# A change to a kernel

A Trainium2 kernel in raw Bass. Each change is traced through the code before it is run; then its result is given, and at the end why.

## The inputs

From the reference program:

~~~python
kernel_name = 'mk_sandwich_d1_jaxref_r8_4f4f7a'
_drawn_inputs = setup_inputs
def setup_inputs(seed: int=0):
    np.random.seed(seed)
    _w = jnp.asarray
    def _L0_attn_setup():
        import jax, jax.numpy as jnp
        import numpy as np
        B, S, D = (4, 128, 128)
        H, M = (16, 64)
        HD = D // H
        key = jax.random.key(seed)
        ks = jax.random.split(key, 8)
        return {'query': jax.random.normal(ks[0], (B, S, D), dtype=jnp.float32), 'w_qkv': jax.random.normal(ks[1], (3 * D, D), dtype=jnp.float32) * D ** (-0.5), 'b_qkv': jax.random.normal(ks[2], (3 * D,), dtype=jnp.float32) * 0.02, 'w_out': jax.random.normal(ks[3], (D, D), dtype=jnp.float32) * D ** (-0.5), 'b_out': jax.random.normal(ks[4], (D,), dtype=jnp.float32) * 0.02, 'freq_q': jax.random.normal(ks[5], (H, M, HD), dtype=jnp.float32), 'freq_k': jax.random.normal(ks[6], (H, M, HD), dtype=jnp.float32), 'freq_v': jax.random.normal(ks[7], (H, M, HD), dtype=jnp.float32)}
    _L0_attn_in = _L0_attn_setup()
    def _L0_ffn_setup():
        import jax, jax.numpy as jnp
        import numpy as np
        B, S, H, F, E, K = (2, 128, 128, 256, 8, 2)
        key = jax.random.key(seed)
        ks = jax.random.split(key, 5)
        scale_h = 1.0 / np.sqrt(H)
        scale_f = 1.0 / np.sqrt(F)
        return {'inputs': jax.random.normal(ks[0], (B, S, H), dtype=jnp.float32), 'router_w': jax.random.normal(ks[1], (H, E), dtype=jnp.float32) * scale_h, 'w1': jax.random.normal(ks[2], (E, H, F), dtype=jnp.float32) * scale_h, 'w3': jax.random.normal(ks[3], (E, H, F), dtype=jnp.float32) * scale_h, 'w2': jax.random.normal(ks[4], (E, F, H), dtype=jnp.float32) * scale_f}
    _L0_ffn_in = _L0_ffn_setup()
    _d = {'L0_attn_query': _L0_attn_in['query'], 'L0_attn_w_qkv': _L0_attn_in['w_qkv'], 'L0_attn_b_qkv': _L0_attn_in['b_qkv'], 'L0_attn_w_out': _L0_attn_in['w_out'], 'L0_attn_b_out': _L0_attn_in['b_out'], 'L0_attn_freq_q': _L0_attn_in['freq_q'], 'L0_attn_freq_k': _L0_attn_in['freq_k'], 'L0_attn_freq_v': _L0_attn_in['freq_v'], 'L0_ffn_router_w': _L0_ffn_in['router_w'], 'L0_ffn_w1': _L0_ffn_in['w1'], 'L0_ffn_w3': _L0_ffn_in['w3'], 'L0_ffn_w2': _L0_ffn_in['w2']}
    _x0 = _d['L0_attn_query']
    _d['L0_attn_query'] = jax.random.normal(jax.random.fold_in(jax.random.key(seed), 1), (8, 512, 128), dtype=_x0.dtype)
    del _x0
    return _d
def setup_inputs(seed=0):
    import zlib
    import numpy as np
    out = dict(_drawn_inputs(seed))
    spreads = {}
    factors = {'L0_attn_b_out': 3.857}
    for name, (base, spread) in spreads.items():
        noise = np.random.default_rng([zlib.crc32(name.encode()), seed]).standard_normal(out[name].shape)
        drawn = base * np.exp(spread * noise) if base else spread * noise
        out[name] = jnp.asarray(drawn.astype(out[name].dtype))
    for name, factor in factors.items():
        out[name] = (out[name] * factor).astype(out[name].dtype)
    return out
~~~

## The kernel

This version passes the check below. Parts that the changes do not touch are left out, as marked.

~~~python
from contextlib import ExitStack
import numpy as np
import concourse.bass as bass
from concourse import mybir
ALU = mybir.AluOpType
ACT = mybir.ActivationFunctionType
AX = mybir.AxisListType
F32 = mybir.dt.float32
F32R = mybir.dt.float32r
BF16 = mybir.dt.bfloat16
I32 = mybir.dt.int32
P = 128
B, S, D = 8, 512, 128
H, M, HD = 16, 64, 8
E, F = 8, 256
FC = F // P
EPS = 1e-5
CUT = float(S - M)
TS = S // P
SEQS = 2
NG = B // SEQS
TG = TS * SEQS
NT = NG * TG
STEP = 8
HALF = STEP // 2
AHEAD = 3
BATCHES = ((0, 1), (1, 3), (3, 4))
NB = len(BATCHES)
BT = [(end - first) * TG for first, end in BATCHES]
BTURNS = [-(-(2 * n + E - 1) // STEP) for n in BT]
FIRST = [sum(BTURNS[:r]) for r in range(NB)]
TURNS = sum(BTURNS)
MOST = max(BT)
ET = max(BTURNS) * STEP
RING = 2 * TG
ZT = 4
ZTURNS = BTURNS[0] + 1, BTURNS[0] + 1 + BT[0] // ZT
NTURNS = ZTURNS[1] + 1, ZTURNS[1] + 1 + BT[0] // ZT
LATE = FIRST[2] + 1
PARTS = ((TG, 3 * TG), (3 * TG, NT - 2), (NT - 2, NT))
OUTS = tuple((k, k + ZT) for k in range(0, NT - ZT, ZT)) + ((NT - ZT, NT - 2), (NT - 2, NT))
BIG = 3.0e38
assert STEP % 2 == 0 and NTURNS[1] <= LATE <= TURNS - 1
def at_least(eng, sem, n):
    if isinstance(n, int) and n <= 0:
        return
    eng.wait_ge(sem, n)
def parts(widths):
    at, n = {}, 0
    for name, w in widths:
        at[name] = slice(n, n + w)
        n += w
    return at, n
FRONT, N_FRONT = parts([("ftab", TS * P), ("wqkv", 3 * D), ("ident", P), ("fq", D), ("fk", D), ("fv", D)])
BACK, N_BACK = parts([("ginv", S), ("wout", D), ("rw", E), ("tri", P), ("down", E), ("keep_small", E * TG), ("keep", E * MOST),
                      ("tile", ET * (E - 1))])
BIAS, N_BIAS = parts([("bqkv", 3 * D), ("bout", D)])
def build(nc, x_in, front_in, back_in, bias_in, w13_in, w2_in, out):
    with ExitStack() as ctx:
        ctx.enter_context(nc.allow_low_precision(reason="sums of small whole numbers, kept as integers"))
        def sb(name, shape, dt=F32):
            return ctx.enter_context(nc.sbuf_tensor(name, shape, dt))
        def bank(name):
            return ctx.enter_context(nc.psum_tensor(name, [P, 512], F32))
        def sem(name):
            return ctx.enter_context(nc.semaphore(name))
        front = sb("front", [P, N_FRONT])
        ftab = front[:, FRONT["ftab"]].rearrange("p (t f) -> p t f", t=TS)
        wqkv = front[:, FRONT["wqkv"]]
        ident = front[:, FRONT["ident"]]
        fq, fk, fv = front[:, FRONT["fq"]], front[:, FRONT["fk"]], front[:, FRONT["fv"]]
        back = sb("back", [P, N_BACK])
        ginv = back[:, BACK["ginv"]]
        wout = back[:, BACK["wout"]]
        rw = back[:, BACK["rw"]]
        tri_f = back[:, BACK["tri"]]
        e_down = back[:, BACK["down"]]
        t_keep = {TG: back[:, BACK["keep_small"]], MOST: back[:, BACK["keep"]]}
        j_row = back[:, BACK["tile"]]
        bias = sb("bias", [1, N_BIAS])
        bout = bias[:, BIAS["bout"]]
        bqkv = sb("bqkv", [1, 3 * D])
        tri = sb("tri", [P, P], BF16)
        ones = sb("ones", [P, P], BF16)
        fold = sb("fold", [P, M])
        eps = sb("eps", [P, 1])
        fqk = sb("fqk", [P, D])
        w13 = sb("w13", [P, E * 2 * F])
        w13h = sb("w13h", [P, E * 2 * F], F32R)
        w13l = sb("w13l", [P, E * 2 * F], F32R)
        w2 = sb("w2", [P, E * 2 * F])
        zero = sb("zero", [P, STEP * P])
        x = sb("x", [P, NT, D])
        shift2 = sb("shift2", [P, NT])
        st1 = sb("st1", [P, NT, 6])
        mean1 = sb("mean1", [P, NT])
        dif1 = sb("dif1", [P, NT])
        m2_1 = sb("m2_1", [P, NT])
        sq1 = sb("sq1", [P, NT])
        var1 = sb("var1", [P, NT])
        sd1 = sb("sd1", [P, NT])
        r1 = sb("r1", [P, NT])
        nm1 = sb("nm1", [P, NT])
        xn = sb("xn", [P, TG, D])
        xft = sb("xft", [P, SEQS, P])
        qw = sb("qw", [P, SEQS, D])
        prod = sb("prod", [P, SEQS, D])
        vw = sb("vw", [P, SEQS, D])
        red = sb("red", [P, SEQS * H])
        NH = SEQS * H
        mx = sb("mx", [NH, 1])
        nmx = sb("nmx", [NH, 1])
        ex = sb("ex", [NH, M])
        exs = sb("exs", [NH, 1])
        ex0 = sb("ex0", [NH, 1])
        tot = sb("tot", [NH, 1])
        rtot = sb("rtot", [NH, 1])
        attn = sb("attn", [NH, 2, M])
        of = sb("of", [P, SEQS, D])
        oft = sb("oft", [P, SEQS, P])
        zs = sb("zs", [P, SEQS, D])
        st2 = sb("st2", [P, TG, 6])
        mean2 = sb("mean2", [P, TG])
        dif2 = sb("dif2", [P, TG])
        m2_2 = sb("m2_2", [P, TG])
        sq2 = sb("sq2", [P, TG])
        var2 = sb("var2", [P, TG])
        sd2 = sb("sd2", [P, TG])
        r2 = sb("r2", [P, TG])
        st3 = sb("st3", [P, TG, 6])
        mean3 = sb("mean3", [P, TG])
        dif3 = sb("dif3", [P, TG])
        m2_3 = sb("m2_3", [P, TG])
        sq3 = sb("sq3", [P, TG])
        var3 = sb("var3", [P, TG])
        sd3 = sb("sd3", [P, TG])
        r3 = sb("r3", [P, TG])
        nm3 = sb("nm3", [P, TG])
        xn2 = sb("xn2", [P, NT, D])
        xn2t = sb("xn2t", [P, SEQS, S])
        m1 = sb("m1", [P, TG])
        m2 = sb("m2", [P, TG])
        i1 = sb("i1", [P, TG])
        i2 = sb("i2", [P, TG])
        eq = sb("eq", [P, TG, E])
        eqd = sb("eqd", [P, TG, E])
        oh1 = sb("oh1", [P, MOST, E])
        oh2 = sb("oh2", [P, MOST, E])
        rest = sb("rest", [P, TG, E])
        last_logits = sb("last_logits", [P, TG * E])
        last_sums = sb("last_sums", [P, 2, E * TG])
        gap = sb("gap", [P, NT])
        e2 = sb("e2", [P, NT])
        e2p = sb("e2p", [P, NT])
        wt1 = sb("wt1", [P, NT])
        wt2 = sb("wt2", [P, NT])
        cnt = sb("cnt", [P, E * MOST], BF16)
        inc = sb("inc", [P, E * MOST])
        pos = sb("pos", [P, E * MOST])
        pos2 = sb("pos2", [P, E * MOST])
        up = sb("up", [P, E], I32)
        tiles = sb("tiles", [P, E], I32)
        cum = sb("cum", [P, E])
        base = sb("base", [P, E])
        slot = sb("slot", [P, E * MOST])
        pick1 = sb("pick1", [P, MOST, E])
        pick2 = sb("pick2", [P, MOST, E])
        slots = sb("slots", [P, 2, NT], I32)
        before = sb("before", [1, ET * 7])
        expert = sb("expert", [1, ET])
        columns = sb("columns", [1, TURNS * STEP], I32)
        xe = sb("xe", [P, STEP, D])
        xh = sb("xh", [P, 2, P], F32R)
        xl = sb("xl", [P, 2, P], F32R)
        gate = sb("gate", [P, 2, F])
        hid = sb("hid", [P, 2, F])
        hidt = sb("hidt", [P, 2, F])
        ye = sb("ye", [P, STEP, D])
        ya = sb("ya", [P, RING, D])
        yb = sb("yb", [P, RING, D])
        za = sb("za", [P, NT, D])
        stz = sb("stz", [P, NT, 6])
        meanz = sb("meanz", [P, NT])
        difz = sb("difz", [P, NT])
        m2_z = sb("m2_z", [P, NT])
        sqz = sb("sqz", [P, NT])
        varz = sb("varz", [P, NT])
        var = sb("var", [P, BT[0]])
        rz = sb("rz", [P, NT])
        sdz = sb("sdz", [P, NT])
        cz = sb("cz", [P, NT])
        shift = sb("shift", [P, NT])
        half = sb("half", [P, TG])
        zn = xn2
        pair = [ctx.enter_context(nc.psum_tensor(f"pair{i}", [P, 2, 512], F32)) for i in range(4)]
        pb = [pair[i // 2][:, i % 2, :] for i in range(8)]
        dft_, small, z_, of_t, route_ = pb[0][:, 0:SEQS * P], pb[1], pb[1][:, P:(SEQS + 1) * P], pb[4], pb[5]
        turned3 = pb[4], pb[0]
        qkv, y = pair[1], pair[3]
        xg, yg = ([nc.dram_tensor(f"{name}{r}", [BTURNS[r] * STEP * P, D], F32, kind="Internal").ap()
                   for r in range(NB)] for name in ("xg", "yg"))
        s_held = sem("waits_passed")
        s_x = sem("x_loaded")
        s_front = sem("front_weights_loaded")
        s_back = sem("back_weights_loaded")
        s_bias = sem("biases_loaded")
        s_we = sem("expert_weights_loaded")
        s_const = sem("constants_ready")
        s_halves = sem("exponents_ready")
        s_fqk = sem("filters_multiplied")
        s_w13 = sem("w13_split")
        s_zero = sem("zero_tile_ready")
        s_xgz = sem("slots_zeroed")
        s_st1 = sem("stats1")
        s_half1 = sem("halves_joined1")
        s_sq1 = sem("difference_squared1")
        s_var1 = sem("variance1")
        s_sd1 = sem("deviation1")
        s_r1 = sem("reciprocal1")
        s_nm1 = sem("shift1_ready")
        s_xn = sem("xn_ready")
        s_dft = sem("dft_done")
        s_xft = sem("xft_copied")
        s_qkvp = sem("qkv_done")
        s_qw = sem("q_filtered")
        s_prod = sem("qk_product")
        s_vw = sem("v_filtered")
        s_red = sem("qk_summed")
        s_sc = sem("scores_done")
        s_mx = sem("max_taken")
        s_nmx = sem("max_negated")
        s_ex = sem("exp_done")
        s_tot = sem("sum_done")
        s_rtot = sem("sum_inverted")
        s_attn = sem("attention_ready")
        s_at = sem("attention_turned")
        s_of = sem("of_ready")
        s_oftp = sem("of_turned")
        s_oft = sem("oft_copied")
        s_zp = sem("z_done")
        s_zs = sem("z_biased")
        s_y = sem("y_done")
        s_st2 = sem("stats2")
        s_half2 = sem("halves_joined2")
        s_sq2 = sem("difference_squared2")
        s_var2 = sem("variance2")
        s_sd2 = sem("deviation2")
        s_r2 = sem("reciprocal2")
        s_x1 = sem("x1_ready")
        s_st3 = sem("stats3")
        s_half3 = sem("halves_joined3")
        s_sq3 = sem("difference_squared3")
        s_var3 = sem("variance3")
        s_sd3 = sem("deviation3")
        s_r3 = sem("reciprocal3")
        s_nm3 = sem("shift3_ready")
        s_xn2 = sem("xn2_ready")
        s_xn2p = sem("xn2_turned")
        s_xn2t = sem("xn2t_copied")
        s_lg = sem("logits_done")
        s_top = sem("top2_steps")
        s_cnt = sem("counts_ready")
        s_last = sem("last_batch_copied")
        s_pfx = sem("prefix_done")
        s_rt = sem("route_steps")
        s_slots = sem("slots_ready")
        s_cols = sem("columns_ready")
        s_scat = [sem(f"rows_scattered_{r}") for r in range(NB)]
        s_gap = sem("gaps_ready")
        s_e2 = sem("gap_exp")
        s_wt = sem("weights_of_pairs")
        s_xeA = sem("rows_loaded_a")
        s_xeB = sem("rows_loaded_b")
        s_xt = sem("tile_turned")
        s_xh = sem("tile_high")
        s_xl = sem("tile_low")
        s_gu = sem("gate_up_done")
        s_silu = sem("silu_done")
        s_h = sem("hidden_ready")
        s_ht = sem("hidden_turned")
        s_hc = sem("hidden_copied")
        s_dn = sem("down_done")
        s_ye = sem("tile_out")
        s_stA = sem("tiles_stored_a")
        s_stB = sem("tiles_stored_b")
        s_gat = [sem("pair_gathered_even"), sem("pair_gathered_odd")]
        s_za = sem("first_weighted")
        s_z = sem("sum_ready")
        s_stz = sem("stats_z")
        s_halfz = sem("halves_joined_z")
        s_sqz = sem("difference_squared_z")
        s_sumz = sem("variance_summed_z")
        s_var = sem("variance_z")
        s_rz = sem("rsqrt_z")
        s_rz2 = sem("deviation_z_inverted")
        s_sdz = sem("deviation_z")
        s_cz = sem("shift_z")
        s_zn = sem("z_scaled")
        s_out = sem("out_ready")
        s_stored = sem("out_stored")
        x_dram = x_in.rearrange("(g t p) d -> g p t d", p=P, t=TG)
        out_dram = out.rearrange("(t p) d -> p t d", p=P)
        N_EXP = 2
        TOP, RT = 11, 11
        PREFIX = 7
        ROUTED = 9
        block = ctx.enter_context(nc.Block())
        @block.sync
        def _(sp):
            for g in range(NG):
                at_least(sp, s_x, 16 * g)
                sp.dma_start(x[:, g * TG:(g + 1) * TG, :], x_dram[g]).then_inc(s_x, 16)
            sp.dma_start(w13[:], w13_in).then_inc(s_we, 16)
            sp.dma_start(w2[:].rearrange("p (e n) -> p e n", n=2 * F)[:, :, 0:FC * D],
                         w2_in.rearrange("p (e n) -> p e n", n=FC * D)).then_inc(s_we, 16)
            sp.wait_ge(s_zero, 1)
            for r in range(NB):
                for turn in range(BTURNS[r]):
                    part = xg[r][turn * STEP * P:(turn + 1) * STEP * P, :]
                    sp.dma_start(part.rearrange("(p j) d -> p (j d)", p=P), zero[:]).then_inc(s_xgz, 16)
            def batch_of(turn):
                return max(r for r in range(NB) if FIRST[r] <= turn)
            def tiles_of(dram, turn, half):
                r = batch_of(turn)
                at = ((turn - FIRST[r]) * STEP + half * HALF) * P
                return dram[r][at:at + HALF * P, :].rearrange("(j p) d -> p j d", p=P)
            def load(turn, half):
                if turn in FIRST:
                    r = batch_of(turn)
                    sp.wait_ge(s_scat[r], 16 * 2 * BT[r])
                at_least(sp, s_xt, STEP * (turn - 1) + HALF * (half + 1))
                sp.dma_start(xe[:, half * HALF:(half + 1) * HALF, :], tiles_of(xg, turn, half)).then_inc(
                    (s_xeA, s_xeB)[half], 16)
            def store(turn, half):
                sp.wait_ge(s_ye, STEP * turn + HALF * (half + 1))
                sp.dma_start(tiles_of(yg, turn, half), ye[:, half * HALF:(half + 1) * HALF, :]).then_inc(
                    (s_stA, s_stB)[half], 16)
            def store_out(k):
                first, end = OUTS[k]
                sp.wait_ge(s_out, end)
                sp.dma_start(out_dram[:, first:end, :], x[:, first:end, :]).then_inc(s_stored, 16)
            stored = 0
            load(0, 0)
            load(0, 1)
            for turn in range(TURNS):
                if turn < TURNS - 1:
                    load(turn + 1, 0)
                if turn:
                    store(turn - 1, 1)
                if turn < TURNS - 1:
                    load(turn + 1, 1)
                store(turn, 0)
                if turn > NTURNS[0] and stored < BT[0] // ZT:
                    store_out(stored)
                    stored += 1
            store(TURNS - 1, 1)
            while stored < len(OUTS):
                store_out(stored)
                stored += 1
            sp.wait_ge(s_stored, 16 * len(OUTS))
        @block.gpsimd
        def _(pool):
            nc.gpsimd.memset(zero[:], 0.0).then_inc(s_zero, 1)
            nc.gpsimd.memset(half[:], -0.5).then_inc(s_halves, 1)
            pool.wait_ge(s_we, 16 * N_EXP)
            nc.gpsimd.tensor_copy(w13h[:], w13[:]).then_inc(s_w13, 1)
            pool.wait_ge(s_w13, 1)
            nc.gpsimd.tensor_tensor(w13l[:], w13[:], w13h[:].bitcast(F32), ALU.subtract).then_inc(s_w13, 1)
            def scatter(r, t):
                k = BATCHES[r][0] * TG + t
                for i in range(2):
                    pool.indirect_dma_start(
                        out=xg[r], out_offset=bass.IndirectOffsetOnAxis(ap=slots[:, i, k:k + 1], axis=0),
                        in_=xn2[:, k, :], in_offset=None).then_inc(s_scat[r], 16)
            pool.wait_ge(s_xgz, 16 * TURNS)
            for r in range(NB):
                pool.wait_ge(s_slots, 2 * (r + 1))
                pool.wait_ge(s_xn2, BATCHES[r][1] * TG)
                for t in range(BT[r]):
                    scatter(r, t)
            pool.wait_ge(s_halves, 1)
            def gather(k, r):
                at_least(pool, s_z, k - RING + 1)
                at_least(pool, s_gat[k % 2], 32 * (k // 2))
                for i, y_ in enumerate((ya, yb)):
                    pool.indirect_dma_start(
                        out=y_[:, k % RING, :], out_offset=None, in_=yg[r],
                        in_offset=bass.IndirectOffsetOnAxis(ap=slots[:, i, k:k + 1], axis=0),
                    ).then_inc(s_gat[k % 2], 16)
            for r in range(NB):
                pool.wait_ge(s_stA, 16 * (FIRST[r] + BTURNS[r]))
                pool.wait_ge(s_stB, 16 * (FIRST[r] + BTURNS[r]))
                for k in range(BATCHES[r][0] * TG, BATCHES[r][1] * TG):
                    gather(k, r)
                if r == 0:
                    pool.wait_ge(s_var, 1)
                    nc.gpsimd.tensor_tensor(rz[:, 0:BT[0]], var[:, 0:BT[0]], half[:], ALU.pow).then_inc(s_rz, 1)
        @block.scalar
        def _(act):
            act.dma_start(front[:], front_in).then_inc(s_front, 16)
            act.dma_start(bias[:], bias_in).then_inc(s_bias, 16)
            act.dma_start(back[:], back_in).then_inc(s_back, 16)
            act.wait_ge(s_const, 1)
            def deviations1(part, n):
                act.wait_ge(s_var1, n)
                nc.scalar.activation(sd1[:, part], var1[:, part], ACT.Sqrt, bias=eps[:], scale=1.0 / D).then_inc(s_sd1, 1)
            def norm1(f, first, end):
                act.wait_ge(s_nm1, (1, 2, 2, 3)[f])
                for t in range(first, end):
                    n = f * TG + t
                    nc.scalar.activation(xn[:, t, :], x[:, n, :], ACT.Identity, bias=nm1[:, n:n + 1],
                                         scale=r1[:, n:n + 1]).then_inc(s_xn, 1)
            def step(f, m, b):
                if f is not None:
                    act.wait_ge(s_dft, f + 1)
                    nc.scalar.activation(xft[:], dft_, ACT.Copy).then_inc(s_xft, 1)
                if f == 1:
                    deviations1(slice(3 * TG, NT), 3)
                if b is not None:
                    act.wait_ge(s_nm3, b + 1)
                    for t in range(TG):
                        n = b * TG + t
                        nc.scalar.activation(xn2[:, n, :], x[:, n, :], ACT.Identity, bias=nm3[:, t:t + 1],
                                             scale=r3[:, t:t + 1]).then_inc(s_xn2, 1)
                if m is not None:
                    act.wait_ge(s_var2, m + 1)
                    nc.scalar.activation(sd2[:], var2[:], ACT.Sqrt, bias=eps[:], scale=1.0 / D).then_inc(s_sd2, 1)
                if b == NG - 1:
                    act.wait_ge(s_gap, NG - 1)
                    nc.scalar.activation(e2[:, 0:NT - TG], gap[:, 0:NT - TG], ACT.Exp, scale=-1.0).then_inc(s_e2, 1)
                if b is not None:
                    for q in range(SEQS):
                        act.wait_ge(s_xn2p, SEQS * b + q + 1)
                        nc.scalar.activation(xn2t[:, q, :], turned3[q], ACT.Copy).then_inc(s_xn2t, 1)
                if f is not None and 0 < f < NG - 1:
                    norm1(f + 1, 0, TS)
                if f is not None:
                    act.wait_ge(s_nmx, f + 1)
                    nc.scalar.activation(ex[:], small[0:NH, 0:M], ACT.Exp, bias=nmx[:], accum_out=exs[:]).then_inc(s_ex, 1)
                    nc.scalar.activation(ex0[:], nmx[:], ACT.Exp).then_inc(s_ex, 1)
                if f is not None and f + 1 < NG:
                    norm1(f + 1, TS if f else 0, TG)
                if m is not None:
                    act.wait_ge(s_var3, m + 1)
                    nc.scalar.activation(sd3[:], var3[:], ACT.Sqrt, bias=eps[:], scale=1.0 / D).then_inc(s_sd3, 1)
                if f is not None:
                    act.wait_ge(s_oftp, f + 1)
                    nc.scalar.activation(oft[:], of_t[:, 0:SEQS * P], ACT.Copy).then_inc(s_oft, 1)
                if f is not None:
                    act.wait_ge(s_zp, f + 1)
                    nc.scalar.activation(zs[:], z_, ACT.Copy).then_inc(s_zs, 1)
# ... lines 452 to 460 left out
            def high(j, k):
                act.wait_ge(s_xt, j + 1)
                nc.scalar.activation(xh[:, k % 2, :], pb[k % 2][:, 0:P], ACT.Copy).then_inc(s_xh, 1)
            def silu(j, k):
                act.wait_ge(s_gu, j + 1)
                nc.scalar.activation(gate[:, k % 2, :], pb[2 + k % 2][:, 0:F], ACT.Silu).then_inc(s_silu, 1)
            def hidden_out(j, k):
                act.wait_ge(s_ht, j + 1)
                nc.scalar.activation(hidt[:, k % 2, :], pb[4 + k % 2][:, 0:F], ACT.Copy).then_inc(s_hc, 1)
            def tile_out(j, k, turn):
                act.wait_ge(s_dn, j + 1)
                if k == 0:
                    at_least(act, s_stA, 16 * turn)
                if k == HALF:
                    at_least(act, s_stB, 16 * turn)
                nc.scalar.activation(ye[:, k, :], pb[6 + k % 2][:, 0:D], ACT.Copy).then_inc(s_ye, 1)
            def tile_step(j, k, turn, last=False):
                if not (last and k + 1 >= STEP):
# ... lines 479 to 497 left out
            for k in range(STEP):
                tile_step((TURNS - 1) * STEP + k, k, TURNS - 1, last=True)
            act.wait_ge(s_gap, NG)
            nc.scalar.activation(e2[:, NT - TG:], gap[:, NT - TG:], ACT.Exp, scale=-1.0).then_inc(s_e2, 1)
# ... lines 502 to 510 left out
        def _(dve):
            V = nc.vector
            V.memset(eps[:], EPS).then_inc(s_const, 1)
            V.memset(ones[:], 1.0).then_inc(s_const, 1)
            def wide(v, n):
                return v.unsqueeze(2).broadcast_to([v.shape[0], v.shape[1], n])
            def every(v, n):
                return v.unsqueeze(1).broadcast_to([v.shape[0], n, v.shape[1]])
            def row(buf, k):
                return buf[:, bass.ds(k, 1), :].rearrange("p a d -> p (a d)")
            def hold(sem_, n):
                dve.wait_ge(sem_, n)
                dve.sem_inc(s_held, 1)
# ... lines 524 to 548 left out
            def step(f, m, b):
                if m is not None:
                    for t in range(TG):
                        if t % TS == 0:
                            hold(s_y, SEQS * m + t // TS + 1)
                        V.bn_stats(st2[:, t, :], y[:, t // TS, t % TS * P:(t % TS + 1) * P]).then_inc(s_st2, 1)
                    dve.wait_ge(s_st2, TG * (m + 1))
                    moments(st2, mean2[:], dif2[:], m2_2[:], sq2[:], var2[:], s_half2, s_sq2, s_var2, m + 1)
                if f is not None:
                    filtered(f)
                if f == 0:
                    scales1(1, 3, 2)
                if m is not None:
                    dve.wait_ge(s_sd2, m + 1)
                    V.reciprocal(r2[:], sd2[:]).then_inc(s_r2, 1)
                    dve.wait_ge(s_r2, m + 1)
                    V.scalar_tensor_tensor(shift2[:, m * TG:(m + 1) * TG], mean2[:], -0.5, r2[:],
                                           ALU.mult, ALU.mult)
                for t in range(TG + 1):
                    if m is not None:
                        residual(m, t)
                    if f is not None and t == 1:
                        largest(f)
                    if f is not None and t == 2:
                        negated(f)
                    if f == 0 and t == 3:
                        centre1(3, NG, 3)
                    if f is not None and t == 4:
                        total(f)
                    if f is not None and t == 5:
                        inverted(f)
                    if f is not None and t == 6:
                        weighted(f)
                if f == 1:
                    scales1(3, NG, 3)
                if m is not None:
                    dve.wait_ge(s_st3, TG * (m + 1))
                    moments(st3, mean3[:], dif3[:], m2_3[:], sq3[:], var3[:], s_half3, s_sq3, s_var3, m + 1)
                if f is not None:
                    spread(f)
                if m is not None:
                    dve.wait_ge(s_sd3, m + 1)
                    V.reciprocal(r3[:], sd3[:]).then_inc(s_r3, 1)
                    dve.wait_ge(s_r3, m + 1)
                    V.scalar_tensor_tensor(nm3[:], mean3[:], -0.5, r3[:], ALU.mult, ALU.mult).then_inc(s_nm3, 1)
                if b is not None:
                    top2(b)
                for r in range(NB):
                    if b is not None and b + 1 == BATCHES[r][1]:
                        route(r)
            def residual(m, t):
                if t < TG:
                    V.scalar_tensor_tensor(row(x, m * TG + t), y[:, t // TS, t % TS * P:(t % TS + 1) * P],
                                           r2[:, t:t + 1], row(x, m * TG + t), ALU.mult, ALU.add).then_inc(s_x1, 1)
                if t > 0:
                    hold(s_x1, m * TG + t)
                    V.bn_stats(st3[:, t - 1, :], row(x, m * TG + t - 1)).then_inc(s_st3, 1)
# ... lines 606 to 614 left out
            def largest(f):
                dve.wait_ge(s_sc, f + 1)
                V.tensor_reduce(mx[:], small[0:NH, 0:M], AX.X, ALU.max).then_inc(s_mx, 1)
            def negated(f):
                dve.wait_ge(s_mx, f + 1)
                V.tensor_scalar(nmx[:], mx[:], 0.0, -1.0, ALU.max, ALU.mult).then_inc(s_nmx, 1)
            def total(f):
                dve.wait_ge(s_ex, 2 * (f + 1))
                V.scalar_tensor_tensor(tot[:], ex0[:], CUT, exs[:], ALU.mult, ALU.add).then_inc(s_tot, 1)
            def inverted(f):
                dve.wait_ge(s_tot, f + 1)
                V.reciprocal(rtot[:], tot[:]).then_inc(s_rtot, 1)
            def weighted(f):
                dve.wait_ge(s_rtot, f + 1)
                V.tensor_scalar(attn[:], every(ex[:], 2), rtot[:, 0:1], None, ALU.mult).then_inc(s_attn, 1)
            def spread(f):
                dve.wait_ge(s_at, f + 1)
                dve.wait_ge(s_vw, f + 1)
                V.tensor_tensor(of[:].rearrange("p s (h e) -> p (s h) e", e=HD),
                                vw[:].rearrange("p s (h e) -> p (s h) e", e=HD),
                                wide(small[:, M:M + NH], HD), ALU.mult).then_inc(s_of, 1)
            def low(j, k):
                dve.wait_ge(s_xh, j + 1)
                V.tensor_tensor(xl[:, k % 2, :], pb[k % 2][:, 0:P], xh[:, k % 2, :].bitcast(F32),
                                ALU.subtract).then_inc(s_xl, 1)
            def hidden(j, k):
                dve.wait_ge(s_silu, j + 1)
                V.tensor_tensor(hid[:, k % 2, :], pb[2 + k % 2][:, F:2 * F], gate[:, k % 2, :],
                                ALU.mult).then_inc(s_h, 1)
            def piece(i):
                if i % 2 == 0:
                    hidden(i // 2, i // 2)
                else:
                    low(i // 2 + 2, i // 2 + 2)
            def place(b):
                return (b - max(first for first, _ in BATCHES if first <= b)) * TG
# ... lines 651 to 656 left out
                def then(ins):
                    nonlocal n
                    ins.then_inc(s_top, 1)
                    if b == NG - 1 and n % TOP % 2 == 1:
                        piece(n % TOP // 2)
                    n = n + 1
                    dve.wait_ge(s_top, n)
# ... lines 664 to 679 left out
            def route(r):
                n, nt = RT * r, BT[r]
                first, tiles_of_batch = BATCHES[r][0] * TG, BTURNS[r] * STEP
                def then(ins):
                    nonlocal n
                    ins.then_inc(s_rt, 1)
                    if r == NB - 1:
                        piece(ROUTED + n % RT)
                    n = n + 1
                    dve.wait_ge(s_rt, n)
                def flat(v):
                    return v[:, 0:E * nt]
                def by_expert(v):
                    return flat(v).rearrange("p (e t) -> p e t", t=nt)
                def by_tile(v):
                    return flat(v).rearrange("p (e t) -> p t e", t=nt)
# ... lines 696 to 702 left out
                then(V.tensor_scalar(tiles[:], up[:], 7, None, ALU.arith_shift_right))
                then(V.tensor_tensor_scan(cum[:], ones[:, 0:E], tiles[:], 0.0, ALU.mult, ALU.add))
                then(V.tensor_tensor(base[:], cum[:], tiles[:], ALU.subtract))
                then(V.tensor_tensor(flat(pos), flat(inc), totals, ALU.subtract))
# ... lines 707 to 719 left out
                V.tensor_reduce(expert[:, 0:tiles_of_batch], ends, AX.X, ALU.add).then_inc(s_cols, 1)
                dve.wait_ge(s_cols, 2 * r + 1)
                V.tensor_scalar(columns[:, FIRST[r] * STEP:FIRST[r] * STEP + tiles_of_batch],
                                expert[:, 0:tiles_of_batch], float(2 * F), None, ALU.mult).then_inc(s_cols, 1)
            centre1(0, 1, 1)
            scales1(0, 1, 1)
            dve.wait_ge(s_front, 16)
            V.tensor_tensor(fold[:, :], ident[:, 0:M], ident[:, M:2 * M], ALU.add).then_inc(s_const, 1)
            V.tensor_tensor(fqk[:], fq, fk, ALU.mult).then_inc(s_fqk, 1)
            dve.wait_ge(s_bias, 16)
            V.tensor_scalar(bqkv[:], bias[:, BIAS["bqkv"]], float(S), None, ALU.mult).then_inc(s_const, 1)
            dve.wait_ge(s_fqk, 1)
            centre1(1, 3, 2)
            step(0, None, None)
            dve.wait_ge(s_back, 16)
            V.tensor_copy(tri[:], tri_f).then_inc(s_const, 1)
            step(1, 0, None)
            step(2, 1, 0)
            step(3, 2, 1)
            def weights(part, n):
                dve.wait_ge(s_e2, n)
                V.tensor_scalar(e2p[:, part], e2[:, part], 1.0, None, ALU.add).then_inc(s_wt, 1)
                dve.wait_ge(s_wt, 3 * n - 2)
                V.reciprocal(wt1[:, part], e2p[:, part]).then_inc(s_wt, 1)
                dve.wait_ge(s_wt, 3 * n - 1)
                V.tensor_tensor(wt2[:, part], wt1[:, part], e2[:, part], ALU.mult).then_inc(s_wt, 1)
                dve.wait_ge(s_wt, 3 * n)
            def first_row(k, odd):
                dve.wait_ge(s_gat[odd], (k >> 1) * 32 + 32)
                V.tensor_scalar(row(za, k), row(ya, wrap(k)), wt1[:, bass.ds(k, 1)], None, ALU.mult).then_inc(s_za, 1)
            def second_row(k):
                dve.wait_ge(s_za, k + 1)
                V.scalar_tensor_tensor(row(za, k), row(yb, wrap(k)), wt2[:, bass.ds(k, 1)], row(za, k),
                                       ALU.mult, ALU.add).then_inc(s_z, 1)
            def sum_moments(k):
                hold(s_z, k + 1)
                V.bn_stats(row(stz, k), row(za, k)).then_inc(s_stz, 1)
            def wrap(k):
                return k & (RING - 1)
            def variances(n, first, end):
                part = slice(first, end)
                dve.wait_ge(s_stz, end)
                moments(stz[:, part, :], meanz[:, part], difz[:, part], m2_z[:, part], sqz[:, part],
                        varz[:, part], s_halfz, s_sqz, s_sumz, n + 1)
            def inverted_deviations(n, first, end):
                part = slice(first, end)
                dve.wait_ge(s_sdz, n)
                V.reciprocal(rz[:, part], sdz[:, part]).then_inc(s_rz2, 1)
                dve.wait_ge(s_rz2, n)
            def shifts(n, first, end):
                part = slice(first, end)
                V.scalar_tensor_tensor(cz[:, part], meanz[:, part], -0.5, rz[:, part], ALU.mult,
                                       ALU.mult).then_inc(s_cz, 1)
                dve.wait_ge(s_cz, 2 * n + 1)
                V.tensor_tensor(shift[:, part], cz[:, part], shift2[:, part], ALU.add).then_inc(s_cz, 1)
            def norm_of(n):
                variances(n, *PARTS[n - 1])
                inverted_deviations(n, *PARTS[n - 1])
                shifts(n, *PARTS[n - 1])
            def added(k):
                dve.wait_ge(s_zn, k + 1)
                V.tensor_tensor(x[:, k, :], zn[:, k, :], x[:, k, :], ALU.add).then_inc(s_out, 1)
            def scaled(k):
                V.scalar_tensor_tensor(row(zn, k), row(za, k), rz[:, bass.ds(k, 1)], row(x, k), ALU.mult,
                                       ALU.add).then_inc(s_zn, 1)
            def shifted(k):
                dve.wait_ge(s_zn, k + 1)
                V.tensor_scalar(row(x, k), row(zn, k), shift[:, bass.ds(k, 1)], None, ALU.add).then_inc(s_out, 1)
            def sums_of(tiles_, finished=()):
                n = len(tiles_)
                for i in range(n + 2):
                    for k in finished[2 * i:2 * i + 2]:
                        added(k)
                    if i < n:
                        first_row(tiles_[i], tiles_[i] % 2)
                    if 0 <= i - 1 < n:
                        second_row(tiles_[i - 1])
                    if 0 <= i - 2 < n:
                        sum_moments(tiles_[i - 2])
            def turn_of(turn, summed=None, normed=None, last=False):
                for k in range(STEP):
                    if not (last and k + AHEAD + 1 >= STEP):
                        low(turn * STEP + k + AHEAD + 1, k + AHEAD + 1)
                    if summed is not None and k % 2 == 0:
                        first_row(summed + k // 2, k // 2 % 2)
                    if summed is not None and k % 2 == 1:
                        second_row(summed + k // 2)
                    if not (last and k + AHEAD >= STEP):
                        hidden(turn * STEP + k + AHEAD, k + AHEAD)
                    if summed is not None and k % 2 == 1:
                        sum_moments(summed + k // 2)
                    if normed is not None and k % 2 == 0:
                        scaled(normed + k // 2)
                    if normed is not None and k % 2 == 1:
                        shifted(normed + k // 2)
            step(None, NG - 1, NG - 2)
            dve.wait_ge(s_lg, NG)
            V.tensor_copy(last_logits[:], pb[6][:, 0:TG * E]).then_inc(s_last, 1)
            dve.wait_ge(s_last, 1)
            top2(NG - 1)
            for i in range(TOP // 2, ROUTED):
                piece(i)
                if i == PREFIX:
                    dve.wait_ge(s_pfx, NB)
                    V.tensor_copy(last_sums[:], pb[1][:, P:P + 2 * E * TG].rearrange("p (a n) -> p a n", a=2)
                                  ).then_inc(s_last, 1)
                    dve.wait_ge(s_last, 2)
            route(NB - 1)
            for i in range(ROUTED + RT, 2 * (STEP + AHEAD) - 1):
                piece(i)
            weights(slice(0, NT - TG), 1)
            with dve.Fori(1, ZTURNS[0]) as turn:
                turn_of(turn)
            with dve.Fori(ZTURNS[0], ZTURNS[1]) as turn:
                turn_of(turn, summed=(turn - ZTURNS[0]) * ZT)
            variances(0, 0, BT[0])
            dve.wait_ge(s_sumz, 1)
            V.tensor_scalar(var[:, 0:BT[0]], varz[:, 0:BT[0]], 1.0 / D, EPS, ALU.mult, ALU.add).then_inc(s_var, 1)
            with dve.Fori(ZTURNS[1], NTURNS[0]) as turn:
                turn_of(turn)
            dve.wait_ge(s_rz, 1)
            shifts(0, 0, BT[0])
            dve.wait_ge(s_cz, 2)
            with dve.Fori(NTURNS[0], NTURNS[1]) as turn:
                turn_of(turn, normed=(turn - NTURNS[0]) * ZT)
            with dve.Fori(LATE, TURNS - 1) as turn:
                turn_of(turn, summed=(turn - LATE) * ZT + BT[0])
            turn_of(TURNS - 1, summed=(TURNS - 1 - LATE) * ZT + BT[0], last=True)
            weights(slice(NT - TG, NT), 2)
            sums_of(range(BT[0] + (TURNS - LATE) * ZT, BT[0] + BT[1]))
            norm_of(1)
            sums_of(range(*PARTS[1]), range(*PARTS[0]))
            norm_of(2)
            sums_of(range(*PARTS[2]), range(*PARTS[1]))
            norm_of(3)
            for k in range(*PARTS[2]):
                added(k)
        @block.tensor
        def _(pe):
            T = nc.tensor
            pe.wait_ge(s_front, 16)
            pe.wait_ge(s_const, 4)
            def turn3(b):
                for q in range(SEQS):
                    pe.wait_ge(s_xn2, TG * b + TS * (q + 1))
                    for t in range(TS):
                        ins = T.transpose(turned3[q][:, t * P:(t + 1) * P], xn2[:, b * TG + q * TS + t, :], ident)
                    ins.then_inc(s_xn2p, 1)
            def logits(b, bank_):
                for q in range(SEQS):
                    pe.wait_ge(s_xn2t, SEQS * b + q + 1)
                    for t in range(TS):
                        n = q * TS + t
                        ins = T.matmul(bank_[:, n * E:(n + 1) * E], xn2t[:, q, t * P:(t + 1) * P], rw,
                                       start=True, stop=True)
                ins.then_inc(s_lg, 1)
            def sums(r, prefix, totals):
                pe.wait_ge(s_cnt, r + 1)
                flat = cnt[:, 0:E * BT[r]]
                T.matmul(prefix, tri[:], flat, start=True, stop=True)
                T.matmul(totals, ones[:], flat, start=True, stop=True).then_inc(s_pfx, 1)
            def transform(f, q):
                pe.wait_ge(s_xn, TG * f + TS * (q + 1))
                for t in range(TS):
                    ins = T.matmul(dft_[:, q * P:(q + 1) * P], xn[:, q * TS + t, :], ftab[:, t, :],
                                   start=(t == 0), stop=(t == TS - 1))
                if q == SEQS - 1:
                    ins.then_inc(s_dft, 1)
            def step(f, m, b):
                if m is not None:
                    pe.wait_ge(s_zs, m + 1)
                    for q in range(SEQS):
                        for t in range(TS):
                            ins = T.matmul(y[:, q, t * P:(t + 1) * P], ginv[:, t * P:(t + 1) * P], zs[:, q, :],
                                           start=True, stop=True)
                        ins.then_inc(s_y, 1)
                if f is not None:
                    for q in range(SEQS):
                        T.matmul(qkv[:, q, 0:3 * D], ident[0:1, :], bqkv[:], start=True, stop=False)
                    pe.wait_ge(s_xft, f + 1)
                    for q in range(SEQS):
                        T.matmul(qkv[:, q, 0:3 * D], xft[:, q, :], wqkv, start=False, stop=True).then_inc(s_qkvp, 1)
                if b is not None:
                    turn3(b)
                if f is not None:
                    pe.wait_ge(s_red, f + 1)
                    T.matmul(small[0:NH, 0:M], red[:], fold[:], start=True, stop=True).then_inc(s_sc, 1)
                if b is not None:
                    at_least(pe, s_slots, 2 * sum(end <= b for _, end in BATCHES))
                    logits(b, route_)
                if f is not None and f + 1 < NG:
                    transform(f + 1, 0)
                if f is not None:
                    pe.wait_ge(s_attn, f + 1)
                    T.matmul(small[:, M:M + NH], attn[:].rearrange("h a m -> h (a m)"), ident[0:NH, 0:NH],
                             start=True, stop=True).then_inc(s_at, 1)
                    pe.wait_ge(s_of, f + 1)
                    for q in range(SEQS):
                        ins = T.transpose(of_t[:, q * P:(q + 1) * P], of[:, q, :], ident)
                    ins.then_inc(s_oftp, 1)
                if f is not None and f + 1 < NG:
                    transform(f + 1, 1)
                if f is not None:
                    for q in range(SEQS):
                        T.matmul(z_[:, q * P:(q + 1) * P], ident[0:1, :], bout, start=True, stop=False)
                        if q == 0:
                            pe.wait_ge(s_oft, f + 1)
                        ins = T.matmul(z_[:, q * P:(q + 1) * P], oft[:, q, :], wout, start=False, stop=True)
                    ins.then_inc(s_zp, 1)
                for r in range(NB):
                    if b is not None and b + 1 == BATCHES[r][1]:
                        sums(r, route_[:, 64:64 + E * BT[r]], route_[:, 64 + E * MOST:64 + E * (MOST + BT[r])])
            transform(0, 0)
            transform(0, 1)
            pe.wait_ge(s_back, 16)
            step(0, None, None)
            pe.wait_ge(s_const, 5)
            step(1, 0, None)
            step(2, 1, 0)
            step(3, 2, 1)
            step(None, NG - 1, NG - 2)
            turn3(NG - 1)
            def turned(j, k, turn):
                if k % STEP == 0:
                    pe.wait_ge(s_xeA, 16 * (turn + 1))
                if k % STEP == HALF:
                    pe.wait_ge(s_xeB, 16 * (turn + 1))
                T.transpose(pb[k % 2][:, 0:P], xe[:, k % STEP, :], ident).then_inc(s_xt, 1)
            cols = [pe.alloc_register(f"columns_{k}") for k in range(STEP + AHEAD)]
            def experts_of(turn, n):
                pe.load(cols[0:n], columns[0:1, bass.ds(turn * STEP, n)])
                return [pe.snap(r, min_val=0, max_val=(E - 1) * 2 * F) for r in cols[0:n]]
            def gate_up(j, k, col):
                pe.wait_ge(s_xl, j + 1)
                out_, c = pb[2 + k % 2][:], k % 2
                hi, lo = w13h[:, bass.ds(col, 2 * F)], w13l[:, bass.ds(col, 2 * F)]
                T.matmul(out_, xh[:, c, :], hi, start=True, stop=False)
                T.matmul(out_, xh[:, c, :], lo, start=False, stop=False)
                T.matmul(out_, xl[:, c, :], hi, start=False, stop=True).then_inc(s_gu, 1)
            def hidden_turned(j, k):
                pe.wait_ge(s_h, j + 1)
                for c in range(FC):
                    ins = T.transpose(pb[4 + k % 2][:, c * P:(c + 1) * P], hid[:, k % 2, c * P:(c + 1) * P], ident)
                ins.then_inc(s_ht, 1)
            def down(j, k, col):
                pe.wait_ge(s_hc, j + 1)
                for c in range(FC):
                    ins = T.matmul(pb[6 + k % 2][:, 0:D], hidt[:, k % 2, c * P:(c + 1) * P],
                                   w2[:, bass.ds(col + c * D, D)], start=(c == 0), stop=(c == FC - 1))
                ins.then_inc(s_dn, 1)
            def transposes(j, k, turn, last=False):
                if not (last and k + 1 >= STEP):
                    hidden_turned(j + 1, k + 1)
                if not (last and k + AHEAD + 1 >= STEP):
                    turned(j + AHEAD + 1, k + AHEAD + 1, turn + (k + AHEAD + 1) // STEP)
            def products(j, k, exp, last=False):
                if not (last and k + AHEAD >= STEP):
                    gate_up(j + AHEAD, k + AHEAD, exp[k + AHEAD])
                down(j, k, exp[k])
            pe.wait_ge(s_xn2t, SEQS * NG)
            turned(0, 0, 0)
            turned(1, 1, 0)
            logits(NG - 1, pb[6])
            pe.wait_ge(s_w13, 2)
            pe.wait_ge(s_we, 16 * N_EXP)
            pe.wait_ge(s_cols, 2)
            exp = experts_of(0, STEP + AHEAD)
            gate_up(0, 0, exp[0])
            turned(2, 2, 0)
            gate_up(1, 1, exp[1])
            hidden_turned(0, 0)
            turned(3, 3, 0)
            gate_up(2, 2, exp[2])
            for k in range(STEP):
                if k == 1:
                    pe.wait_ge(s_xl, 4)
                    sums(NB - 1, pb[1][:, P:P + E * TG], pb[1][:, P + E * TG:P + 2 * E * TG])
                transposes(k, k, 0)
                products(k, k, exp)
            pe.wait_ge(s_cols, 2 * NB)
            with pe.Fori(1, TURNS - 1) as turn:
                for k in range(STEP):
                    transposes(turn * STEP + k, k, turn)
                    if k == 0:
                        exp = experts_of(turn, STEP + AHEAD)
                    products(turn * STEP + k, k, exp)
            for k in range(STEP):
                j = (TURNS - 1) * STEP + k
                transposes(j, k, TURNS - 1, last=True)
                if k == 0:
                    exp = experts_of(TURNS - 1, STEP)
                products(j, k, exp, last=True)
def kernel(L0_attn_query, L0_attn_w_qkv, L0_attn_b_qkv, L0_attn_w_out, L0_attn_b_out, L0_attn_freq_q,
           L0_attn_freq_k, L0_attn_freq_v, L0_ffn_router_w, L0_ffn_w1, L0_ffn_w3, L0_ffn_w2):
    import concourse.bacc as bacc
    from concourse.bass_utils import run_bass_kernel_spmd
    f32 = np.float32
    def both_halves(w):
        w = np.transpose(np.asarray(w), (1, 0, 2)).reshape(M, D)
        return np.concatenate([w, w], axis=0)
    angle = 2 * np.pi * (np.outer(np.arange(S), np.arange(M)) % S) / S
    ftab = np.concatenate([np.cos(angle), np.sin(angle)], axis=1).astype(f32)
    w_qkv, w_out = np.asarray(L0_attn_w_qkv), np.asarray(L0_attn_w_out)
    front = {"ftab": ftab.reshape(TS, P, P).transpose(1, 0, 2).reshape(P, TS * P), "wqkv": w_qkv.T,
             "ident": np.eye(P, dtype=f32), "fq": both_halves(L0_attn_freq_q), "fk": both_halves(L0_attn_freq_k),
             "fv": both_halves(L0_attn_freq_v)}
    tile = np.repeat(np.arange(ET), E - 1)
    back = {"ginv": ftab.T, "wout": w_out.T, "rw": np.asarray(L0_ffn_router_w),
            "tri": np.triu(np.ones((P, P), f32), 1), "down": np.tile(8 - np.arange(E, dtype=f32), (P, 1)),
            "keep_small": np.tile((np.arange(TG) > 0).astype(f32), (P, E)),
            "keep": np.tile((np.arange(MOST) > 0).astype(f32), (P, E)), "tile": np.tile(tile.astype(f32), (P, 1))}
    bias = np.concatenate([np.asarray(L0_attn_b_qkv), np.asarray(L0_attn_b_out)])[None]
    w1, w3, w2 = (np.asarray(w) for w in (L0_ffn_w1, L0_ffn_w3, L0_ffn_w2))
    arrays = {
        "query": np.asarray(L0_attn_query).reshape(B * S, D),
        "front": np.concatenate([front[name] for name in FRONT], axis=1),
        "back": np.concatenate([back[name] for name in BACK], axis=1),
        "bias": bias,
        "w13": np.concatenate([w1, w3], axis=2).transpose(1, 0, 2).reshape(D, E * 2 * F),
        "w2": w2.reshape(E, FC, P, D).transpose(2, 0, 1, 3).reshape(P, E * FC * D),
    }
    nc = bacc.Bacc("TRN2", target_bir_lowering=False, num_devices=1)
    ins, args = {}, []
    for name, a in arrays.items():
        ins[f"in_{name}"] = np.ascontiguousarray(a)
        args.append(nc.dram_tensor(f"in_{name}", a.shape, mybir.dt.from_np(a.dtype), kind="ExternalInput").ap())
    out = nc.dram_tensor("out_x", (B * S, D), F32, kind="ExternalOutput").ap()
    build(nc, *args, out)
    r = run_bass_kernel_spmd(nc, [ins], core_ids=[0])
    return r.results[0]["out_x"].reshape(B, S, D)
~~~

## The check

Each version is built for the chip and then run in the instruction-level simulator with its race detector on. The run must end, and the outputs must be finite and agree with the reference within bounds. A version can fail by a data race, a semaphore race, a deadlock, NaN or inf, wrong values, a read of memory that it has not written, or a refusal by the build. The simulator fills memory that was never written with NaN and refuses most reads of bytes that still belong to an earlier tile. The race detector takes semaphore waits and drains, with what follows from them, as order. Queue order serves between TensorE's matmuls and transposes, except in the row-tile case below; on another engine it does not order a compute instruction's write after an earlier compute instruction's read, whatever the distance. It also counts as data races, when nothing orders them, two engines on one PSUM bank and 32-partition quadrant, reads included; two matmuls from different row tiles of one tiling mode into one bank and quadrant; and two Pool instructions in which different Q7 cores both read or both write the same 16 partitions, the cores being counted from each operand's start partition. A wait on an engine's compute instruction covers its earlier compute instructions. Most reads of SBUF or PSUM bytes last written under another tensor's name are refused, padding included.

## Change 1, to the kernel above

~~~diff
--- before.py
+++ after.py
@@ -39,6 +39,7 @@
 LATE = FIRST[2] + 1
 PARTS = ((TG, 3 * TG), (3 * TG, NT - 2), (NT - 2, NT))
 OUTS = tuple((k, k + ZT) for k in range(0, NT - ZT, ZT)) + ((NT - ZT, NT - 2), (NT - 2, NT))
+WAIT_START, WAIT_RED, WAIT_ATTENTION, WAIT_OF, WAIT_Z, WAIT_COUNTS = 70, 16, 24, 12, 8, 70
 BIG = 3.0e38
 assert STEP % 2 == 0 and NTURNS[1] <= LATE <= TURNS - 1
 def at_least(eng, sem, n):
@@ -857,6 +858,11 @@
         @block.tensor
         def _(pe):
             T = nc.tensor
+            def keep_busy(n, bank_):
+                for _ in range(n):
+                    T.matmul(bank_[:, 512 - P:512], ones[:], ones[:], start=True, stop=True)
+            pe.wait_ge(s_const, 2)
+            keep_busy(WAIT_START, pb[5])
             pe.wait_ge(s_front, 16)
             pe.wait_ge(s_const, 4)
             def turn3(b):
@@ -887,6 +893,7 @@
                     ins.then_inc(s_dft, 1)
             def step(f, m, b):
                 if m is not None:
+                    keep_busy(WAIT_Z, pb[4])
                     pe.wait_ge(s_zs, m + 1)
                     for q in range(SEQS):
                         for t in range(TS):
@@ -902,6 +909,7 @@
                 if b is not None:
                     turn3(b)
                 if f is not None:
+                    keep_busy(WAIT_RED, pb[1])
                     pe.wait_ge(s_red, f + 1)
                     T.matmul(small[0:NH, 0:M], red[:], fold[:], start=True, stop=True).then_inc(s_sc, 1)
                 if b is not None:
@@ -910,9 +918,11 @@
                 if f is not None and f + 1 < NG:
                     transform(f + 1, 0)
                 if f is not None:
+                    keep_busy(WAIT_ATTENTION, pb[0])
                     pe.wait_ge(s_attn, f + 1)
                     T.matmul(small[:, M:M + NH], attn[:].rearrange("h a m -> h (a m)"), ident[0:NH, 0:NH],
                              start=True, stop=True).then_inc(s_at, 1)
+                    keep_busy(WAIT_OF, pb[0])
                     pe.wait_ge(s_of, f + 1)
                     for q in range(SEQS):
                         ins = T.transpose(of_t[:, q * P:(q + 1) * P], of[:, q, :], ident)
@@ -926,6 +936,8 @@
                             pe.wait_ge(s_oft, f + 1)
                         ins = T.matmul(z_[:, q * P:(q + 1) * P], oft[:, q, :], wout, start=False, stop=True)
                     ins.then_inc(s_zp, 1)
+                if f is None:
+                    keep_busy(WAIT_COUNTS, pb[0])
                 for r in range(NB):
                     if b is not None and b + 1 == BATCHES[r][1]:
                         sums(r, route_[:, 64:64 + E * BT[r]], route_[:, 64 + E * MOST:64 + E * (MOST + BT[r])])
~~~

### Trace

1. The hunks, in order.
- Constants `WAIT_*` = 70, 16, 24, 12, 8, 70; no buffer.
- `keep_busy(n, bank_)`: n matmuls `ones` × `ones`, `start=True`, into `bank_[:, 384:512]`, all 128 partitions, no increment. First call on pb[5] after `pe.wait_ge(s_const, 2)`.
- `WAIT_Z` on pb[4] before `s_zs`.
- `WAIT_RED` on pb[1] before `s_red`.
- `WAIT_ATTENTION` and `WAIT_OF` on pb[0], before `s_attn` and `s_of`.
- `WAIT_COUNTS` on pb[0] when f is None, before `sums`.

2. Operands. `ones` is [128,128] bf16 in SBUF and the output is 128 fp32 columns of one bank: legal. `ones` is written by VectorE's second memset; the printed `s_const` increments are all VectorE's, so 2 covers it. No semaphore count changes. The Trainium skill, "PSUM — Partial Sum Buffer", states that two engines on one bank and quadrant collide even at disjoint columns, so banks decide, not columns.

3. `WAIT_START`, pb[5]: first other users are `logits(0)` in step(2,1,0) and its readers, far behind TensorE's later increments. Closed.

4. `WAIT_Z`, pb[4] (`of_t`, `turned3[0]`). In step(f,m,b) it is first. Previous-step readers: ScalarE's `oft` copy, closed by `pe.wait_ge(s_oft, f + 1)`; the `xn2t[:, 0]` copy, closed by `s_xn2t` in `logits`. Columns 384:512 are rewritten by `turn3` t=3 afterwards. The next readers wait on `s_xn2p` and `s_oftp`, later on the TensorE queue.

5. `WAIT_RED`, pb[1] (`small`, `z_` at 128:384). Readers of step f-1: `largest` and Exp precede `s_attn`; `spread` is covered by `s_of`; the `zs` copy by `pe.wait_ge(s_zs, m + 1)` at the top with m = f-1. For f=0 none exist. Next readers wait on `s_sc`. No open group sits in pb[1] then. Closed.

6. `WAIT_ATTENTION`/`WAIT_OF`, pb[0] (`dft_` 0:256, `turned3[1]` 0:512). The `xft` copy of f is covered by `s_xft` ≥ f+1 earlier; the `xn2t[:, 1]` copy by `logits` waiting `s_xn2t` ≥ 2b+2. Do the bits break `transform`? `transform(f + 1, 0)` ends its group (t=3) before the fillers; `transform(f + 1, 1)` begins with `start=True` after them. Clearing bits leaves data in 0:128 intact. The next copy waits `s_dft` ≥ f+2, given after. At f=3, b=1 the same waits hold.

7. `WAIT_COUNTS`, only step(None, 3, 2). Order: `turn3(2)`, `s_slots`, `logits(2)` waiting `s_xn2t` ≥ 6, then fillers on pb[0]; ScalarE's copy of `turned3[1]` for b=2 is increment 6, so it is done. Next: `sums(1)`, `turn3(3)` writing pb[0] on the same queue, and ScalarE reads after `s_xn2p` ≥ 8. VectorE's `low` waits `s_xh`, behind `s_xt`, later still. This closes as well.

8. Step 4 again for the last step, step(None,3,2): previous step(3,2,1) has `s_oft` ≥ 4 and `s_xn2t` ≥ 4 passed. Closed. For step(1,0,None): `s_oft` ≥ 1 passed in step 0's z section. Columns 384:512 of pb[4] hold 128.0 but `oft` reads 0:256 only.

9. Do fillers clobber live data? pb[5]: `sums` writes `route_[:, 64:64+8·BT]` and from 64+128=192 to 192+128=320, and the filler there runs only at the start. pb[1] 384:512: `z_` ends at 384; `last_sums` 128:256; `low` reads 0:128. pb[0] 384:512: `turned3[1]` is live only from `turn3` to the copy; fillers in step f come after `logits`. No live value is hit. All views belong to the same `pair` tensors, so no foreign-name read arises.

10. Row tiles. The check counts two matmuls from different row tiles of one tiling mode into one bank and quadrant, when nothing orders them. Fillers use 128 rows from partition 0; the neighbours with `ident[0:1, :]` and `ident[0:NH, 0:NH]` also start at partition 0, row tile 0. The Trainium skill, "TensorE: Matmul & The Clock Gate", states matmuls start and end in program order, so filler writes to the same columns are ordered.

11. Deadlock: the only new wait, `s_const` ≥ 2, is met by VectorE's first two instructions, which wait on nothing.

12. Unprinted: the bodies of filtered, top2, route and ScalarE's lines 452–460 are left out and not guessed at. `filtered` increments suggest `qkv` (pair[1]), untouched; pb[5] readers run long after the start filler.

13. Weighing. Each filler sits after a printed wait covering the last foreign reader of its bank and before the increment releasing the next. The riskiest access is the pb[0] filler against ScalarE's copy of `turned3[1]`, closed by `pe.wait_ge(s_xn2t, SEQS * b + q + 1)` in `logits`; next the pb[1] filler against the `zs` copy, closed by `pe.wait_ge(s_zs, m + 1)`. The version is expected to pass.

Verdict before the run: it passes the check (chance of passing: 88 in 100).

### Result

The version passed the check.

## Why change 1 passed

A near version failed with a data race:

~~~text
PsumBankConflict: PSUM bank conflict (core 0): DVE READ(pair2) and the earlier PE WRITE(pair2) both use PSUM bank 5, partitions 0-31, and nothing orders them: the earlier instruction is PE instruction #332 and engine DVE is only synchronized with PE instructions through #320.
Prior Instruction I-2925 :  PE Matmult out=[dt.float32@pair2_set+896:[[1024, 128], [1, 128]]] in=[dt.bfloat16@ones_set:[[128, 128], [1, 128]], dt.bfloat16@ones_set:[[128, 128], [1, 128]]] start_tensor_calc=True stop_tensor_calc=True tile_size=(128, 128) tile_position=(0, 0) 
[cut]
~~~

From that version to this one:

~~~diff
--- before.py
+++ after.py
@@ -199,5 +199,4 @@
         turned3 = pb[4], pb[0]
         qkv, y = pair[1], pair[3]
-        idle_ = pb[5][:, 512 - P:512]
         xg, yg = ([nc.dram_tensor(f"{name}{r}", [BTURNS[r] * STEP * P, D], F32, kind="Internal").ap()
                    for r in range(NB)] for name in ("xg", "yg"))
@@ -860,9 +859,9 @@
         def _(pe):
             T = nc.tensor
-            def keep_busy(n):
+            def keep_busy(n, bank_):
                 for _ in range(n):
-                    T.matmul(idle_, ones[:], ones[:], start=True, stop=True)
+                    T.matmul(bank_[:, 512 - P:512], ones[:], ones[:], start=True, stop=True)
             pe.wait_ge(s_const, 2)
-            keep_busy(WAIT_START)
+            keep_busy(WAIT_START, pb[5])
             pe.wait_ge(s_front, 16)
             pe.wait_ge(s_const, 4)
@@ -895,5 +894,5 @@
             def step(f, m, b):
                 if m is not None:
-                    keep_busy(WAIT_Z)
+                    keep_busy(WAIT_Z, pb[4])
                     pe.wait_ge(s_zs, m + 1)
                     for q in range(SEQS):
@@ -911,5 +910,5 @@
                     turn3(b)
                 if f is not None:
-                    keep_busy(WAIT_RED)
+                    keep_busy(WAIT_RED, pb[1])
                     pe.wait_ge(s_red, f + 1)
                     T.matmul(small[0:NH, 0:M], red[:], fold[:], start=True, stop=True).then_inc(s_sc, 1)
@@ -920,9 +919,9 @@
                     transform(f + 1, 0)
                 if f is not None:
-                    keep_busy(WAIT_ATTENTION)
+                    keep_busy(WAIT_ATTENTION, pb[0])
                     pe.wait_ge(s_attn, f + 1)
                     T.matmul(small[:, M:M + NH], attn[:].rearrange("h a m -> h (a m)"), ident[0:NH, 0:NH],
                              start=True, stop=True).then_inc(s_at, 1)
-                    keep_busy(WAIT_OF)
+                    keep_busy(WAIT_OF, pb[0])
                     pe.wait_ge(s_of, f + 1)
                     for q in range(SEQS):
@@ -939,5 +938,5 @@
                     ins.then_inc(s_zp, 1)
                 if f is None:
-                    keep_busy(WAIT_COUNTS)
+                    keep_busy(WAIT_COUNTS, pb[0])
                 for r in range(NB):
                     if b is not None and b + 1 == BATCHES[r][1]:
~~~

The fillers change no live value, so the risk is the bank. The message and the Trainium skill, "PSUM — Partial Sum Buffer", agree on the rule: two engines on one bank and quadrant must be ordered, even at disjoint columns.

The near version sent every filler to `idle_ = pb[5][:, 512 - P:512]`, the `pair2_set+896` (512+384) of I-2925. That bank is `route_`, which `logits(b, route_)` fills for VectorE. Counting matmuls and transposes: 70+8, then 72 and 88, give 238. In step(2,1,0), 16+4+8+17+8+4+25 more make the `s_at` matmul #320. The 12 fillers of `keep_busy(WAIT_OF)` end at #332. VectorE's wait that reaches farthest on TensorE is `s_at` in `spread`, and its following read of bank 5, likely in `top2(0)` (body left out), is unordered against those 12.

This version uses `keep_busy(WAIT_OF, pb[0])`. The earlier readers of pb[0] are finished through `pe.wait_ge(s_xft, f + 1)` and `pe.wait_ge(s_xn2t, SEQS * b + q + 1)` in `logits`. The next reader waits on `s_dft` or `s_xn2p`, both incremented by later matmuls. Bank 5 keeps only `WAIT_START`, issued before `logits(0)`. The pass is a simulator result; the chip is not run.

The trace in hindsight. Steps 3 to 7 decided it, pairing each filler's bank with the last and next foreign reader.

Step 6 is false in one clause. "At f=3, b=1 the same waits hold" takes in `s_dft` ≥ f+2, but at f=3 no `transform(f + 1, …)` runs and `s_dft` stops at 4. The next reader of pb[0] is the `turned3[1]` copy behind `s_xn2p` ≥ 6.

Step 7's ScalarE read "after `s_xn2p` ≥ 8" and step 12's remarks on `filtered` and the pb[5] readers rested on left-out lines. The result settles these, and step 10's row-tile question, for the simulator only.

To carry over. When dummy matmuls are added before TensorE waits, check each by its PSUM bank and quadrant, not only by its columns: where another engine uses the same bank and quadrant, semaphore waits or drains, with what follows from them, must order the last ScalarE or VectorE access there before the fillers, and the next such access after the last filler.
